# A change to a kernel

A Trainium2 kernel in raw Bass. Each change is traced through the code before it is run; then its result is given, and at the end why.

## The inputs

The reference program's inputs, by name, type and shape:

~~~text
x: float32 [12500, 32]
src: int32 [200000]
dst: int32 [200000]
edge_attr_32: float32 [200000, 32]
edge_attr_4: float32 [200000, 4]
L0_gnn_W1: float32 [32, 64]
L0_gnn_b1: float32 [64]
L0_gnn_W2: float32 [64, 256]
L0_gnn_b2: float32 [256]
L0_gnn_si_w0: float32 [8, 8]
L0_gnn_si_w1: float32 [8, 8]
L1_gnn_eps: float32 [1]
~~~

## The kernel

This version passes the check below. Parts that the changes do not touch are left out, as marked.

~~~python
from contextlib import ExitStack
import numpy as np
import concourse.bass as bass
from concourse import mybir
from concourse.alu_op_type import AluOpType as ALU
F32 = mybir.dt.float32
I32 = mybir.dt.int32
BF16 = mybir.dt.bfloat16
F16 = mybir.dt.float16
ACT = mybir.ActivationFunctionType
AX = mybir.AxisListType
P = 128
N_NODES, D = 12500, 32
N_EDGES, D_EDGE, D_MLP, MUL = 200000, 32, 64, 8
SLOTS = -(-N_NODES // P)
NODES = SLOTS * P
TILES = 8
GROUP = TILES * P
QUAD = TILES // 2 * P
SUBS = P // D_EDGE
SUB = GROUP // SUBS
GROUPS = 2 * -(-N_EDGES // (2 * GROUP))
EDGES = GROUPS * GROUP
PAIRS = GROUPS // 2
WIN = P
W_NUMEL = 4 * MUL * MUL
ALPHA = 0.25
C110 = 1.0 / float(np.sqrt(3.0))
SI_SCALE = 1.0 / float(np.sqrt(MUL))
EPS = 1e-5
TO_INTEGER = 1.5 * 2.0 ** 23
CHUNK = 16
CHUNKS = -(-SLOTS // CHUNK)
PARTS = 3
STEPS = [0, 16, 32, 48, 64, 80, 92, SLOTS]
BANK_SLOTS = 5
OUT_CHUNK = 3 * BANK_SLOTS
OUT_CHUNKS = -(-SLOTS // OUT_CHUNK)
SPLIT = PARTS * D
SPAN = 12
BANK = 512
SLOTS_BANK = -(-SLOTS // 3)
BANK_KEYS = SLOTS_BANK * SPAN
COUNTED = 3 * BANK_KEYS
GATHERED = 6
CTILES = 2 * TILES - GATHERED
SPREAD = CTILES * SPAN
FAR_COL, ANY_COL, BASE_COL, LO_COL = 2, 6, 7, 8
ROW = LO_COL + CTILES + CTILES % 2
PRE = 4
FIRST_PRE = 2
ONLINE = CTILES - PRE
SPOTS = (2, 2, 2, 2, 2, 2)
ROUNDS = 3 * PRE
KEYED = 4
AHEAD = 2
WINDOWS_AT = ONLINE // 2 - 1
ADD_AT = WINDOWS_AT + 2
TURN_AT = WINDOWS_AT - 1
HALVES = [(0, GATHERED // 2), (GATHERED // 2, GATHERED)]
def online_tiles(i):
    return range(CTILES) if isinstance(i, int) and i < FIRST_PRE else range(PRE, CTILES)
def online_before(i):
    if isinstance(i, int) and i < FIRST_PRE:
        return CTILES * i
    return ONLINE * i + FIRST_PRE * PRE
def piece(i, k):
    steps = len(online_tiles(i))
    return range(SLOTS * k // steps, SLOTS * (k + 1) // steps)
def build(nc, x, src, src_gathered, dst_gathered, src_counted, dst_counted, dst_groups, dst_tiles, edge_t, sh, w1, b1, w2, b2, si0, si1, eps, out):
    table_1 = nc.dram_tensor("table_1", (NODES, D), F32).ap()
    table_2 = nc.dram_tensor("table_2", (NODES, SPLIT), BF16).ap()
    pre_table = nc.dram_tensor("pre_table", (PAIRS, P, PRE * COUNTED), BF16).ap()
    group_table = nc.dram_tensor("group_table", (PAIRS * ROW,), I32).ap()
    ctx = ExitStack()
    with ctx:
        def sb(name, shape, dt=F32):
            return ctx.enter_context(nc.sbuf_tensor(name, shape, dt))
        def ps(name, shape):
            return ctx.enter_context(nc.psum_tensor(name, shape, F32))
        def sem(name):
            return ctx.enter_context(nc.semaphore(name))
        x_nm = sb("x_nm", [P, SLOTS, D])
        by_node = lambda ap: ap.rearrange("p (s d) -> p s d", d=D)
        space_nodes = sb("space_nodes", [P, 2 * SLOTS * D])
        space_edges = sb("space_edges", [P, max(CTILES * COUNTED // 2, 5120)])
        h_nm = by_node(space_nodes[:, 0:SLOTS * D])
        scratch = by_node(space_nodes[:, SLOTS * D:])
        counts = [space[:, 0:CTILES * COUNTED // 2].bitcast(BF16)
                  .rearrange("p (t s n) -> p t s n", t=CTILES, n=SPAN)
                  for space in (space_edges, space_nodes)]
        h_split = sb("h_split", [P, SLOTS, SPLIT], BF16)
        part = [h_split[:, :, n * D:(n + 1) * D] for n in range(PARTS)]
        staged = [space_nodes[:, u * PRE * COUNTED // 2:(u + 1) * PRE * COUNTED // 2].bitcast(BF16)
                  .rearrange("p (t n) -> p t n", t=PRE) for u in range(2)]
        taken_split = [0]
        def in_split(n):
            a = taken_split[0]
            taken_split[0] = a + n
            return h_split[:, :, :].rearrange("p s d -> p (s d)").bitcast(F32)[:, a:a + n]
        dst_g = h_split[0:PAIRS, :, :].rearrange("p s d -> p (s d)").bitcast(I32)[:, 0:2 * GROUP]\
            .rearrange("p (j e) -> p j e", j=2)
        stat = sb("stat", [P, 4, SLOTS])
# ... lines 104 to 141 left out
        def in_keys(*shape):
            a, n = taken[0], int(np.prod(shape))
            taken[0] = a + n
            dims = " ".join(f"d{k}" for k in range(len(shape)))
            sizes = {f"d{k}": v for k, v in enumerate(shape)}
            return space_keys[:, a:a + n].rearrange(f"p ({dims}) -> p {dims}", **sizes)
        counted_t = sb("counted_t", [SPLIT, SPREAD])
        counted_sb = [sb(f"counted_sb{u}", [SPREAD, SPLIT]) for u in range(2)]
        tile_iota = sb("tile_iota", [SPREAD, CTILES], I32)
        tile_below = sb("tile_below", [SPREAD, CTILES])
        tile_mask = sb("tile_mask", [SPREAD, CTILES])
        tile_node = sb("tile_node", [SPREAD, CTILES])
        node_in_tile = sb("node_in_tile", [SPREAD, 1])
        column = sb("column", [SPREAD, PAIRS])
        place = [sb(f"place{u}", [SPREAD, WIN]) for u in range(2)]
        z_split = [sb(f"z_split{u}", [P, GATHERED, SPLIT], BF16) for u in range(2)]
        z_fallback = sb("z_fallback", [P, CTILES, SPLIT], BF16)
        idx_fallback = sb("idx_fallback", [P, CTILES], I32)
        idx = [sb(f"idx{j}", [P, TILES], I32) for j in range(2)]
# ... lines 161 to 164 left out
        hid = [space_edges[:, q * QUAD:(q + 1) * QUAD] for q in range(2)]
        onehot = [sb(f"onehot{j}", [P, TILES, WIN]) for j in range(2)]
        msg = [in_keys(TILES, D) for j in range(2)]
        onehot_2 = [oh[:, :, :].rearrange("p t n -> p (t n)")[:, 0:GATHERED * WIN // 2].bitcast(BF16)
                    .rearrange("p (t n) -> p t n", n=WIN) for oh in onehot]
        distance = space_edges[:, 1024:2048].rearrange("p (t n) -> p t n", n=WIN)
        z_v = in_keys(2, 3, TILES // 2, MUL)
        z_s = in_keys(TILES, 2 * MUL)
        v_sh = in_keys(TILES, MUL, 3)
        products_a, products_bc = space_edges[:, 2048:3072], space_edges[:, 3072:5120]
        prod_a = [space_edges[:, 2048 + 512 * q:2560 + 512 * q]
                  .rearrange("p (t o i) -> p t o i", o=MUL, i=2 * MUL) for q in range(2)]
        prod_bc = [space_edges[:, 3072 + 1024 * q:4096 + 1024 * q]
                   .rearrange("p (t c o i) -> p t c o i", c=4, o=MUL, i=MUL) for q in range(2)]
        iota_key_i = h_split[:, :, :].rearrange("p s d -> p (s d)")[:, 4 * GROUP:4 * GROUP + 2 * COUNTED]\
            .bitcast(I32)
        key_tmp = [space_edges[:, 1024 + 1000 * n:1024 + 1000 * n + PAIRS * CTILES] for n in range(2)]
        sums = in_keys(TILES, 4, MUL)
        p_sh = in_keys(TILES, 3, MUL)
        far = sb("far", [P, CTILES])
        onehot_far = [in_split(TILES * WIN).rearrange("p (t n) -> p t n", n=WIN),
                      onehot[0][:, :, :].rearrange("p t n -> p (t n)")[:, GATHERED * WIN // 2:TILES * WIN]
                      .bitcast(BF16).rearrange("p (t n) -> p t n", n=WIN)]
        offset = space_nodes[:, PRE * COUNTED:PRE * COUNTED + PAIRS * CTILES]
        of_tile_sb = offset[0:SPREAD, :].rearrange("p (i t) -> p i t", t=CTILES)
        pre_part = [in_split(PRE * P // 2).bitcast(BF16).rearrange("p (t n) -> p t n", n=P) for u in range(2)]
        pre_key = [in_split(COUNTED // 2).bitcast(BF16) for t in range(PRE)]
        rows_of = [slice(SPLIT, P), slice(0, SPLIT)]
        acc_sb = sb("acc_sb", [P, NODES + WIN])
        acc = [acc_sb[rows_of[k], :] for k in range(2)]
        banks = [ps(f"banks{q}", [P, 3 * BANK]) for q in range(2)]
        w_ps = [b[:, 0:2 * BANK].rearrange("p (t n) -> p t n", n=W_NUMEL) for b in banks]
        ht_ps = [b[:, 2 * BANK:] for b in banks]
        hid_ps = [banks[1][q * D_MLP:(q + 1) * D_MLP, 2 * BANK:] for q in range(2)]
        counts_ps = [b[:, :].rearrange("p (b n) -> p b n", n=BANK) for b in banks]
        nm_ps = [counts_ps[c // 3 % 2][:, c % 3, :] for c in range(len(STEPS) - 1)]
        win_bank = ps("win_bank", [P, BANK])
        win_ps = win_bank[:, 0:WIN]
        counted_win_ps = win_bank[rows_of[1], WIN:2 * WIN]
        last_bank = ps("last_bank", [P, BANK])
        far_ps = [win_bank[rows_of[0], WIN:2 * WIN], win_ps[rows_of[1], :]]
        pre_ps = [banks[0][:, 2 * BANK:2 * BANK + BANK_KEYS], last_bank[:, 0:BANK_KEYS]]
        counted_ps = last_bank[0:SPLIT, 0:SPREAD]
        turned_ps = win_bank[0:SPREAD, 2 * WIN:2 * WIN + SPLIT]
        s_x = sem("s_x")
        s_weights = sem("s_weights")
        s_dst = sem("s_dst")
        s_group_out = sem("s_group_out")
        s_group_in = sem("s_group_in")
        s_si = sem("s_si")
        s_iota = sem("s_iota")
        s_iota_f = sem("s_iota_f")
        s_ident = sem("s_ident")
        s_zero = sem("s_zero")
        s_ones = sem("s_ones")
        s_lo_hi = sem("s_lo_hi")
        s_past = sem("s_past")
        s_w2 = sem("s_w2")
        s_inv = sem("s_inv")
        s_flags = sem("s_flags")
        s_eps = sem("s_eps")
        s_base = sem("s_base")
        s_tables = sem("s_tables")
        s_ln = sem("s_ln")
        s_sq = sem("s_sq")
        s_std = sem("s_std")
        s_h = sem("s_h")
        s_table = [sem("s_table1"), sem("s_table2")]
        s_ht = sem("s_ht")
        s_ht_sb = sem("s_ht_sb")
        s_si_mm = sem("s_si_mm")
        s_x1 = sem("s_x1")
        s_nm = [sem("s_nm1"), sem("s_nm2")]
        s_nm_add = [sem("s_nm_add1"), sem("s_nm_add2")]
        s_x3 = sem("s_x3")
        s_total = sem("s_total")
# ... lines 241 to 288 left out
        s_counts_out = sem("s_counts_out")
        s_counted = sem("s_counted")
        s_counted_t = sem("s_counted_t")
        s_turned = sem("s_turned")
        s_counted_sb = sem("s_counted_sb")
# ... lines 294 to 299 left out
        def _(sp):
# ... lines 301 to 315 left out
            def loads(g, i, j, first):
                if not first:
                    sp.wait_ge(s_z[0][j], 16 * TILES * i)
                sp.dma_start(idx[j][:, :], src[g, :, :]).then_inc(s_idx[0][j], 16)
                if not first:
                    sp.wait_ge(s_hid_mm, 2 * g - 2)
                sp.dma_start(edge_sb[j][:, :], edge_t[g, :, :]).then_inc(s_edge[j], 16)
                if not first:
                    sp.wait_ge(s_msg, g - 1)
                sp.dma_start(sh_sb[j][:, :, :], sh[g, :, :, :]).then_inc(s_sh[j], 16)
# ... lines 326 to 335 left out
            def pre_out(i, u):
                sp.wait_ge(s_pre_staged, ROUNDS * (i - FIRST_PRE + 1))
                sp.dma_start(pre_table[i, :, :], staged[u][:, :, :].rearrange("p t n -> p (t n)"))\
                  .then_inc(s_pre_out, 16)
# ... lines 340 to 356 left out
            for c, (a, b) in enumerate(zip(STEPS, STEPS[1:])):
                sp.wait_ge(s_split, c + 1)
                sp.dma_start(table_2.rearrange("(p s) d -> p s d", s=SLOTS)[:, a:b, :],
                             h_split[:, a:b, :]).then_inc(s_table[1], 16)
            def idx_in(i, u, gathers):
                sp.wait_ge(s_z[1][u], 16 * GATHERED * gathers)
                sp.dma_start(idx[u][:, 0:GATHERED], src_gathered[i, :, :]).then_inc(s_idx[1][u], 16)
            def pre_in(i, u):
                sp.wait_ge(s_counted, i - 1)
                sp.dma_start(counts[u][:, 0:PRE, :, :].rearrange("p t s n -> p (t s n)"),
                             pre_table[i, :, :]).then_inc(s_pre_in[u], 16)
# ... lines 368 to 382 left out
        def _(pool):
            pool.iota(iota_i[:, :], pattern=[[1, P]], base=0, channel_multiplier=0).then_inc(s_iota, 1)
            pool.iota(iota_key_i, pattern=[[1, COUNTED]], base=0, channel_multiplier=0)\
                .then_inc(s_iota, 1)
            pool.iota(tile_iota[:, :], pattern=[[-SPAN, CTILES]], base=0, channel_multiplier=1)\
                .then_inc(s_iota, 1)
            pool.memset(identity[:, :], 0.0).then_inc(s_ident, 1)
# ... lines 390 to 413 left out
            def gather(k, table_dram, z, i, j):
                pool.wait_ge(s_idx[k][j], 16 * (i + 1))
                pool.sem_inc(s_started, 1)
                for t in range(TILES):
                    pool.indirect_dma_start(
                        out=z[j][:, t, :], out_offset=None, in_=table_dram,
                        in_offset=bass.IndirectOffsetOnAxis(ap=idx[j][:, t:t + 1], axis=0),
                    ).then_inc(s_z[k][j], 16)
# ... lines 422 to 428 left out
            for c, (a, b) in enumerate(zip(STEPS, STEPS[1:])):
# ... lines 430 to 433 left out
                pool.tensor_tensor(part[2][:, a:b, :], scratch[:, a:b, :], part[1][:, a:b, :], ALU.subtract)\
                    .then_inc(s_split, 1)
            pool.wait_ge(s_table[1], 16 * (len(STEPS) - 1))
            def fallback(i):
                flag = pool.value_load(table[0:1, i, FAR_COL + 3:FAR_COL + 4], min_val=0, max_val=1)
                with pool.If(flag):
                    rows = pool.value_load(fallback_rows[0:1, bass.ds(i, 1)], min_val=0,
                                           max_val=16 * CTILES * PAIRS)
                    if not isinstance(i, int) or i >= 1:
                        pool.wait_ge(s_win[1], i)
                        pool.sem_inc(s_started, 1)
# ... lines 445 to 453 left out
            def gather_pair(n, u):
                pool.wait_ge(s_idx[1][u], 16 * (n + 1))
                pool.sem_inc(s_started, 1)
                for t in range(GATHERED):
                    pool.indirect_dma_start(
                        out=z_split[u][:, t, :], out_offset=None, in_=table_2,
                        in_offset=bass.IndirectOffsetOnAxis(ap=idx[u][:, t:t + 1], axis=0),
                    ).then_inc(s_z[1][u], 16)
# ... lines 462 to 473 left out
        def _(act):
            def norm(k):
                act.wait_ge(s_ln, 3 * k + 2)
                act.activation(scratch[:, :, :], h_nm[:, :, :], ACT.Square).then_inc(s_sq, 1)
                act.wait_ge(s_ln, 3 * k + 3)
                act.wait_ge(s_eps, 1)
                act.activation(stat[:, 2, :], stat[:, 1, :], ACT.Sqrt, bias=eps_ln[:, :],
                               scale=1.0 / D).then_inc(s_std, 1)
            norm(0)
            for n in range(-(-SLOTS // 4)):
                rows = min(4, SLOTS - 4 * n) * D
                act.wait_ge(s_ht, n + 1)
                if n >= 2:
                    act.wait_ge(s_si_mm, n - 1)
                act.activation(h_t[0:rows, n % 2, :], ht_ps[n % 2][0:rows, 0:P], ACT.Copy,
                               scale=SI_SCALE).then_inc(s_ht_sb, 1)
            act.wait_ge(s_weights, 16 * (SUBS + 4))
            act.wait_ge(s_ones, 2)
            def hidden(g, first):
                for q in range(2):
                    act.wait_ge(s_hid_mm, 2 * g + q + 1)
                    if not first:
                        act.wait_ge(s_w_mm, 2 * g + q - 1)
                    act.activation(hid[q][0:D_MLP, :], hid_ps[q], ACT.Relu,
                                   bias=b1_sb[:, :]).then_inc(s_hid, 1)
            def one_hot(g, j):
                if not (isinstance(g, int) and g == 0):
                    act.wait_ge(s_onehot[0], g)
                for t in range(TILES):
                    act.activation(distance[:, t, :], neg_iota[:, :], ACT.Abs, scale=-1.0,
                                   bias=neg_loc[:, bass.ds(g * TILES + t, 1)]).then_inc(s_distance, 1)
                if not isinstance(g, int) or g >= 2:
                    act.wait_ge(s_win[0], g - 1)
                act.wait_ge(s_distance, TILES * (g + 1))
                act.activation(onehot[j][:, :, :], distance[:, :, :], ACT.Relu, bias=1.0,
                               scale=-1.0).then_inc(s_onehot[0], 1)
            def scaled(g, i, j):
                act.wait_ge(s_z[0][j], 16 * TILES * (i + 1))
                act.wait_ge(s_sh[j], 16 * (i + 1))
                if not (isinstance(g, int) and g == 0):
                    act.wait_ge(s_prod, 2 * g)
                for t in range(TILES):
                    act.activation(z_v[:, t // 4, :, t % 4, :],
                                   z[j][:, t, 0:3 * MUL].rearrange("p (m i) -> p m i", m=3), ACT.Copy,
                                   scale=sh_sb[j][:, t, 0:1]).then_inc(s_scaled, 1)
            def staging(i, u, spot):
                first = sum(SPOTS[0:spot])
                for r in range(first, first + SPOTS[spot]):
                    act.wait_ge(s_pre_mm, ROUNDS * (i - FIRST_PRE) + r + 1)
                    if r == 0 and (not isinstance(i, int) or i >= FIRST_PRE + 2):
                        act.wait_ge(s_pre_out, 16 * (i - FIRST_PRE - 1))
                    t, b = divmod(r, 3)
                    act.activation(staged[u][:, t, b * BANK_KEYS:(b + 1) * BANK_KEYS],
                                   pre_ps[(ROUNDS * u + r) % 2], ACT.Copy).then_inc(s_pre_staged, 1)
            def group(i, u, j):
                pre = not isinstance(i, int) or i >= FIRST_PRE
                hidden(2 * i + j, False)
                if j == 0 and (not isinstance(i, int) or i - 1 >= FIRST_PRE):
                    staging(i - 1, 1 - u, 5)
                if j == 1 and pre:
                    staging(i, u, 2)
                one_hot(2 * i + j, j)
                if pre:
                    staging(i, u, 3 * j)
                    staging(i, u, 3 * j + 1)
                scaled(2 * i + j, i, j)
# ... lines 540 to 554 left out
            with act.Fori(3, PAIRS // 2) as n:
                for u in range(2):
                    for j in range(2):
                        group(2 * n + u, u, j)
            staging(PAIRS - 1, (PAIRS - 1) % 2, 5)
            steps = list(zip(STEPS, STEPS[1:]))
            def deviation(c):
                a, b = steps[c]
                act.wait_ge(s_var, c + 1)
                act.activation(stat[:, 2, a:b], stat[:, 1, a:b], ACT.Sqrt, bias=eps_ln[:, :],
                               scale=1.0 / D).then_inc(s_std, 1)
            def squares(c):
                a, b = steps[c]
                act.wait_ge(s_centered, c + 1)
                act.activation(scratch[:, a:b, :], h_nm[:, a:b, :], ACT.Square).then_inc(s_sq, 1)
            def high(c):
                a, b = steps[c]
                act.wait_ge(s_h, 1 + c + 1)
                act.activation(part[0][:, a:b, :], h_nm[:, a:b, :], ACT.Copy).then_inc(s_high, 1)
            def middle(c):
                a, b = steps[c]
                act.wait_ge(s_rest, c + 1)
                act.activation(part[1][:, a:b, :], scratch[:, a:b, :], ACT.Copy).then_inc(s_middle, 1)
            n_steps = len(steps)
            for c in range(n_steps + 2):
                if 0 <= c - 1 < n_steps:
                    deviation(c - 1)
                if 0 <= c - 2:
                    middle(c - 2)
                if c < n_steps:
                    squares(c)
                if 0 <= c - 1 < n_steps:
                    high(c - 1)
            def counted_out(i):
                act.wait_ge(s_counted, i - 1)
                if not isinstance(i, int) or i >= 3:
                    act.wait_ge(s_turned, i - 2)
                act.activation(counted_t[:, :], counted_ps, ACT.Copy).then_inc(s_counted_t, 1)
            def turned_out(i, u):
                act.wait_ge(s_turned, i - 1)
                if not isinstance(i, int) or i >= 4:
                    act.wait_ge(s_counted_win, i - 3)
                act.activation(counted_sb[u][:, :], turned_ps, ACT.Copy).then_inc(s_counted_sb, 1)
            def counts_out(i, u):
                old = not isinstance(i, int) or i >= 2
                if old:
                    counted_out(i)
                for k, t in enumerate(online_tiles(i)):
                    if k == TURN_AT + 1 and old:
                        turned_out(i, u)
                    act.wait_ge(s_counts_mm, online_before(i) + k + 1)
                    act.activation(
                        counts[u][:, t, :, :].rearrange("p (b s) n -> p b (s n)", b=3),
                        counts_ps[(online_before(i if isinstance(i, int) else FIRST_PRE + u) + k) % 2][:, :, 0:BANK_KEYS],
                        ACT.Copy).then_inc(s_counts_out, 1)
            act.wait_ge(s_w_mm, 2 * GROUPS)
            act.wait_ge(s_onehot[0], GROUPS)
            counts_out(0, 0)
            act.wait_ge(s_x3, n_steps)
            act.wait_ge(s_split, n_steps)
            for i in range(1, 4):
                counts_out(i, i % 2)
            with act.Fori(2, PAIRS // 2) as n:
                for u in range(2):
                    counts_out(2 * n + u, u)
            for u in range(2):
                counted_out(PAIRS + u)
                turned_out(PAIRS + u, u)
        @block.tensor
        def _(pe):
            def far_sums(k, i, j, rows, group):
                flag = pe.value_load(table[0:1, i, FAR_COL + 2 * k + j:FAR_COL + 2 * k + j + 1],
                                     min_val=0, max_val=1)
                with pe.If(flag):
                    done = pe.value_load(far_rounds[k][0:1, bass.ds(group, 1)], min_val=0,
                                         max_val=GROUPS * SLOTS)
                    if k == 1 and j == 1:
                        gathered = pe.value_load(fallback_rows[0:1, bass.ds(i, 1)], min_val=0,
                                                 max_val=16 * CTILES * PAIRS)
                        pe.wait_ge(s_fallback_z, gathered + 16 * CTILES)
                        pe.sem_inc(s_far_done, 1)
                    with pe.Fori(0, SLOTS) as w:
                        pe.wait_ge(s_far_onehot[k], done + w + 1)
                        pe.wait_ge(s_far_acc[k], done + w + 1)
                        tiles = TILES if k == 0 else CTILES if j else GATHERED
                        for t in range(tiles):
                            mm = pe.matmul(far_ps[k], rows[:, t, :], onehot_far[k][:, t, :],
                                           start=(t == 0), stop=(t == tiles - 1))
                        mm.then_inc(s_far_win[k], 1)
                    pe.wait_ge(s_far_acc[k], done + SLOTS + 1)
                    pe.sem_inc(s_far_done, 1)
            def window_sums(k, rows, onehot):
                tiles = GATHERED if k else TILES
                for t in range(tiles):
                    mm = pe.matmul(win_ps[rows_of[k], :], rows[:, t, :], onehot[:, t, :],
                                   start=(t == 0), stop=(t == tiles - 1))
                mm.then_inc(s_win[k], 1)
            def to_node_major():
                for c, (a, b) in enumerate(zip(STEPS, STEPS[1:])):
                    if c >= 6:
                        pe.wait_ge(s_nm_add[0], c - 5)
                    for s in range(a, b):
                        mm = pe.transpose(nm_ps[c][:, (s - a) * D:(s - a + 1) * D], acc[0][:, s:NODES:SLOTS],
                                          identity[rows_of[0], rows_of[0]])
                    mm.then_inc(s_nm[0], 1)
            def parts_to_node_major():
                for c in range(OUT_CHUNKS):
                    if c >= 2:
                        pe.wait_ge(s_nm_add[1], c - 1)
                    for s in range(c * OUT_CHUNK, min((c + 1) * OUT_CHUNK, SLOTS)):
                        b, n = divmod(s % OUT_CHUNK, BANK_SLOTS)
                        mm = pe.transpose(counts_ps[c % 2][:, b, n * SPLIT:(n + 1) * SPLIT],
                                          acc[1][:, s:NODES:SLOTS], identity[rows_of[1], rows_of[1]])
                    mm.then_inc(s_nm[1], 1)
            pe.wait_ge(s_ident, 2)
            pe.wait_ge(s_h, 1)
            pe.wait_ge(s_si, 16 * (P // MUL))
            n_fours = -(-SLOTS // 4)
            def self_product(n):
                rows = min(4, SLOTS - 4 * n) * D
                c = n // 4
                nm = w_ps[c % 2][:, 0:2, :].rearrange("p a d -> p (a d)")
                pe.wait_ge(s_ht_sb, n + 1)
                if n % 4 == 0 and c >= 2:
                    pe.wait_ge(s_x1, c - 1)
                pe.matmul(nm[:, (n % 4) * P:(n % 4) * P + rows], h_t[0:rows, n % 2, :],
                          si_sb[0:rows, 0:rows], start=True, stop=True).then_inc(s_si_mm, 1)
# ... lines 682 to 693 left out
            def hidden(g, i, j, first):
                pe.wait_ge(s_edge[j], 16 * (i + 1))
                for q in range(2):
                    if first:
                        pe.wait_ge(s_ht_sb, n_fours)
                    else:
                        pe.wait_ge(s_hid, 2 * g + q - 1)
                    for b in range(2):
                        mm = pe.matmul(hid_ps[q][:, b * SUB:(b + 1) * SUB],
                                       w1_sb[:, 2 * q + b, :], edge_sb[j][:, :], start=True, stop=True)
                    mm.then_inc(s_hid_mm, 1)
            def pre_counts(i, u, spot):
                first = sum(SPOTS[0:spot])
                for r in range(first, first + SPOTS[spot]):
                    t, b = divmod(r, 3)
                    pe.wait_ge(s_pre_keyed, (PRE + 1) * (i - FIRST_PRE) + t + 2)
                    if not (isinstance(i, int) and i == FIRST_PRE and r < 2):
                        pe.wait_ge(s_pre_staged, ROUNDS * (i - FIRST_PRE) + r - 1)
                    pe.matmul(pre_ps[(ROUNDS * u + r) % 2], pre_part[u][:, t, :],
                              pre_key[t][:, b * BANK_KEYS:(b + 1) * BANK_KEYS],
                              start=True, stop=True).then_inc(s_pre_mm, 1)
            def weights(i, u, j, first):
                g = 2 * i + j
                for q in range(2):
                    if q == 1 and (not isinstance(i, int) or i >= FIRST_PRE):
                        pre_counts(i, u, 3 * j)
                    pe.wait_ge(s_hid, 2 * g + q + 1)
# ... lines 721 to 724 left out
                    for t in range(4):
                        mm = pe.matmul(w_ps[q][:, t, :], hid[q][:, t * P:(t + 1) * P], w2_sb[:, :],
                                       start=True, stop=True)
                    mm.then_inc(s_w_mm, 1)
            def trip(i, u):
                pre = not isinstance(i, int) or i >= FIRST_PRE
                for j in range(2):
                    g = 2 * i + j
                    weights(i, u, j, isinstance(i, int) and g == 0)
                    if not (isinstance(i, int) and g == GROUPS - 1):
                        hidden(g + 1, i + j, 1 - j, False)
                    if pre:
                        pre_counts(i, u, 3 * j + 1)
                    if not (isinstance(i, int) and g == 0):
                        pe.wait_ge(s_msg, g)
                        pe.wait_ge(s_onehot[0], g)
                        far_sums(0, i if j else i - 1, 1 - j, msg[1 - j], g - 1)
                        if not (isinstance(i, int) and g == 1):
                            pe.wait_ge(s_acc[0], g - 1)
                        window_sums(0, msg[1 - j], onehot[1 - j])
                    if pre:
                        pre_counts(i, u, 3 * j + 2)
            hidden(0, 0, 0, True)
            pe.wait_ge(s_tables, 4)
            for i in range(4):
                trip(i, i % 2)
            with pe.Fori(2, PAIRS // 2 - 1) as n:
                for u in range(2):
                    trip(2 * n + u, u)
            for i in (PAIRS - 2, PAIRS - 1):
                trip(i, i % 2)
            pe.wait_ge(s_msg, GROUPS)
            pe.wait_ge(s_onehot[0], GROUPS)
            far_sums(0, PAIRS - 1, 1, msg[1], GROUPS - 1)
            pe.wait_ge(s_acc[0], GROUPS - 1)
            window_sums(0, msg[1], onehot[1])
            pe.wait_ge(s_acc[0], GROUPS)
            pe.wait_ge(s_pre_staged, ROUNDS * (PAIRS - FIRST_PRE))
            to_node_major()
            def counted_sums(i, u, k):
                if k == 0:
                    pe.wait_ge(s_counts_out, online_before(i))
                    if isinstance(i, int):
                        if i - 1 >= FIRST_PRE:
                            pe.wait_ge(s_pre_in[1 - u], 16 * ((i - 1) // 2))
                    elif u == 0:
                        pe.wait_ge(s_pre_in[1], 8 * i - 16)
                    else:
                        pe.wait_ge(s_pre_in[0], 8 * i - 8)
                    if not isinstance(i, int) or i >= 2:
                        pe.wait_ge(s_counted_t, i - 1)
                for s in piece(i, k):
                    mm = pe.matmul(counted_ps.rearrange("d (t n) -> d t n", n=SPAN), h_split[:, s, :],
                                   counts[1 - u][:, :, s, :],
                                   start=(s == 0), stop=(s == SLOTS - 1))
                if k == len(online_tiles(i)) - 1:
                    mm.then_inc(s_counted, 1)
            def turned(i):
                pe.wait_ge(s_counted_t, i - 1)
                pe.wait_ge(s_acc[1], i)
                if not isinstance(i, int) or i >= 3:
                    pe.wait_ge(s_counted_acc, i - 2)
                pe.transpose(turned_ps, counted_t[:, :], identity[0:SPLIT, 0:SPLIT]).then_inc(s_turned, 1)
            def counted_window(i, u):
                pe.wait_ge(s_counted_sb, i - 1)
                pe.wait_ge(s_place, i - 1)
                pe.matmul(counted_win_ps, counted_sb[u][:, :], place[u][:, :], start=True, stop=True)\
                  .then_inc(s_counted_win, 1)
            def second_layer(i, n, u):
                phase = online_before(i if isinstance(i, int) else FIRST_PRE + u)
                for k in range(len(online_tiles(i))):
                    tile, b4 = online_before(i) + k, (phase + k) % KEYED
                    if k == 0:
                        flag = pe.value_load(table[0:1, i, ANY_COL:ANY_COL + 1], min_val=0, max_val=1)
                    pe.wait_ge(s_keyed, 2 * (tile + 1))
                    if not (isinstance(i, int) and tile < 2):
                        pe.wait_ge(s_counts_out, tile - 1)
                    for b in range(3):
                        mm = pe.matmul(counts_ps[(phase + k) % 2][:, b, 0:BANK_KEYS], is_part[b4][:, :],
                                       is_key[b4][:, b * BANK_KEYS:(b + 1) * BANK_KEYS],
                                       start=True, stop=True)
                    mm.then_inc(s_counts_mm, 1)
                    if not isinstance(i, int) or i >= 1:
                        counted_sums(i, u, k)
                    if k == TURN_AT and (not isinstance(i, int) or i >= 2):
                        turned(i)
                    if k == WINDOWS_AT:
                        pe.wait_ge(s_z[1][u], 16 * GATHERED * (n + 1))
                        pe.wait_ge(s_onehot[1], len(HALVES) * (i + 1))
                        if not isinstance(i, int) or i >= 1:
                            pe.wait_ge(s_acc[1], i)
                        if not isinstance(i, int) or i >= 3:
                            pe.wait_ge(s_counted_acc, i - 2)
                        if not isinstance(i, int) or i >= 2:
                            pe.wait_ge(s_counted_sb, i - 1)
                        with pe.If(flag):
                            far_sums(1, i, 0, z_split[u], 2 * i)
                            far_sums(1, i, 1, z_fallback, 2 * i + 1)
                        window_sums(1, z_split[u], onehot_2[u])
                        if not isinstance(i, int) or i >= 2:
                            counted_window(i, u)
            pe.wait_ge(s_nm_add[0], len(STEPS) - 1)
            pe.wait_ge(s_hid, 2 * GROUPS)
            pe.wait_ge(s_split, len(STEPS) - 1)
            for i in range(4):
                second_layer(i, i // 2, i % 2)
            with pe.Fori(2, PAIRS // 2) as n:
                for u in range(2):
                    second_layer(2 * n + u, n, u)
            for k in range(ONLINE):
                counted_sums(PAIRS, 0, k)
            turned(PAIRS)
            pe.wait_ge(s_counted_acc, PAIRS - 2)
            counted_window(PAIRS, 0)
            pe.wait_ge(s_counted_acc, PAIRS - 1)
            pe.wait_ge(s_counted_t, PAIRS)
            pe.transpose(turned_ps, counted_t[:, :], identity[0:SPLIT, 0:SPLIT]).then_inc(s_turned, 1)
            counted_window(PAIRS + 1, 1)
            pe.wait_ge(s_counted_acc, PAIRS)
            parts_to_node_major()
        @block.vector
        def _(dve):
            def norm(k):
                dve.tensor_reduce(stat[:, 0, :], x_nm[:, :, :], AX.X, ALU.add).then_inc(s_ln, 1)
                dve.wait_ge(s_ln, 3 * k + 1)
                dve.scalar_tensor_tensor(
                    out=h_nm[:, :, :], in0=stat[:, 0, :].unsqueeze(2).broadcast_to([P, SLOTS, D]),
                    scalar=-1.0 / D, in1=x_nm[:, :, :], op0=ALU.mult, op1=ALU.add).then_inc(s_ln, 1)
                dve.wait_ge(s_sq, k + 1)
                dve.tensor_reduce(stat[:, 1, :], scratch[:, :, :], AX.X, ALU.add).then_inc(s_ln, 1)
                dve.wait_ge(s_std, k + 1)
                dve.reciprocal(stat[:, 3, :], stat[:, 2, :]).then_inc(s_inv, 1)
                dve.wait_ge(s_inv, k + 1)
                dve.scalar_tensor_tensor(
                    out=h_nm[:, :, :], in0=h_nm[:, :, :], scalar=0.0,
                    in1=stat[:, 3, :].unsqueeze(2).broadcast_to([P, SLOTS, D]),
                    op0=ALU.max, op1=ALU.mult).then_inc(s_h, 1)
            for k in range(2):
                dve.sem_inc(s_far_acc[k], 1)
                dve.sem_inc(s_far_win[k], 1)
            dve.memset(eps_ln[:, :], EPS).then_inc(s_eps, 1)
            dve.memset(ones_row[:, :], 1.0).then_inc(s_eps, 1)
            for q in range(2):
# ... lines 868 to 876 left out
            dve.wait_ge(s_lo_hi, 2)
            dve.scalar_tensor_tensor(out=past[:, :], in0=lo_hi[:, :, 1], scalar=float(-WIN),
                                     in1=lo_hi[:, :, 0], op0=ALU.add, op1=ALU.subtract)\
               .then_inc(s_past, 1)
# ... lines 881 to 900 left out
            dve.scalar_tensor_tensor(out=tile_past[:, CTILES:CTILES + 1], in0=counted_lo_hi[:, 1, :],
                                     scalar=float(SPAN - WIN), in1=counted_lo_hi[:, 0, :],
                                     op0=ALU.add, op1=ALU.subtract).then_inc(s_past, 1)
            dve.wait_ge(s_past, 2)
            dve.tensor_reduce(tile_past[:, CTILES + 1:], tile_past[:, 0:CTILES + 1], AX.X, ALU.max)\
               .then_inc(s_past, 1)
            dve.wait_ge(s_past, 3)
            dve.tensor_scalar(base_flag[:, FAR_COL + 3:FAR_COL + 4], tile_past[:, CTILES + 1:], float(SPAN),
                              None, ALU.is_ge).then_inc(s_base, 1)
            dve.wait_ge(s_base, 6)
# ... lines 911 to 960 left out
            def far_windows(k, i, j, group):
                flag = dve.value_load(table[0:1, i, FAR_COL + 2 * k + j:FAR_COL + 2 * k + j + 1],
                                      min_val=0, max_val=1)
                with dve.If(flag):
# ... lines 965 to 967 left out
                    away = far[:, 0:tiles]
                    if k == 1 and j == 1:
                        nodes = dst_c[:, bass.ds(i * CTILES, CTILES)]
                        dve.tensor_scalar(away, key[:, bass.ds(i * CTILES, CTILES)], -1.0, None,
                                          ALU.is_le).then_inc(s_far_dst[k], 1)
                    else:
                        at = i if k else group
                        nodes = dst_i[:, bass.ds(at * tiles, tiles)]
                        dve.tensor_scalar(away, neg_loc[:, bass.ds(at * tiles, tiles)],
                                          float(-WIN), None, ALU.is_le).then_inc(s_far_dst[k], 1)
                    dve.drain()
                    dve.scalar_tensor_tensor(out=away, in0=nodes, scalar=1.0,
# ... lines 980 to 982 left out
                    with dve.Fori(0, SLOTS) as w:
                        dve.drain()
                        dve.wait_ge(s_far_win[k], done + w + 1)
                        dve.tensor_tensor(
                            onehot_far[k][:, 0:tiles, :],
                            neg_iota[:, :].unsqueeze(1).broadcast_to([P, tiles, WIN]),
                            away.unsqueeze(2).broadcast_to([P, tiles, WIN]),
                            ALU.is_equal).then_inc(s_far_onehot[k], 1)
                        dve.drain()
                        dve.tensor_scalar(away, away, float(WIN), None, ALU.add)
                        dve.wait_ge(s_far_win[k], done + w + 2)
                        window = acc[k][:, bass.ds(w * WIN, WIN)]
                        dve.tensor_tensor(window, window, far_ps[k], ALU.add)\
                           .then_inc(s_far_acc[k], 1)
                    dve.wait_ge(s_far_acc[k], done + SLOTS + 1)
                    dve.sem_inc(s_far_done, 1)
            def accumulate(k, i, j, done, group, first):
                if not first:
                    dve.wait_ge(s_acc[k], done)
                far_windows(k, i, j, group)
                base = dve.value_load(table[0:1, i, j:j + 1], min_val=0, max_val=NODES - 1)
                def add():
                    dve.wait_ge(s_win[k], done + 1)
                    window = acc[k][:, bass.ds(base, WIN)]
                    dve.tensor_tensor(window, window, win_ps[rows_of[k], :], ALU.add)\
                       .then_inc(s_acc[k], 1)
                return add
            def messages(g, i, j, first):
                out_m, zz, s = msg[j], z[j], sh_sb[j]
# ... lines 1012 to 1051 left out
                if not first:
                    dve.wait_ge(s_p_sh, g)
                    dve.wait_ge(s_msg, g)
                if not isinstance(g, int) or g >= 2:
                    dve.wait_ge(s_win[0], g - 1)
                dve.wait_ge(s_prod_bc, 4 * (g + 1))
# ... lines 1058 to 1061 left out
                dve.tensor_reduce(out_m[:, :, 3 * MUL:],
                                  products_a.rearrange("p (t o i) -> p t o i", o=MUL, i=2 * MUL),
                                  AX.X, ALU.add).then_inc(s_sum_a, 1)
                add = None if isinstance(g, int) and g == 0 else \
                    accumulate(0, i if j else i - 1, 1 - j, g - 1, g - 1, isinstance(g, int) and g == 1)
                dve.wait_ge(s_sum_bc, g + 1)
                dve.tensor_tensor(
# ... lines 1069 to 1080 left out
            def columns():
                dve.tensor_scalar(tile_below[:, :], tile_iota[:, :], float(SPAN), None, ALU.is_lt)
                dve.drain()
                dve.scalar_tensor_tensor(out=tile_mask[:, :], in0=tile_iota[:, :], scalar=0.0,
                                         in1=tile_below[:, :], op0=ALU.is_ge, op1=ALU.mult)
                dve.drain()
                dve.tensor_tensor(tile_node[:, :], tile_iota[:, :], tile_mask[:, :], ALU.mult)
                dve.tensor_tensor(of_tile_sb[:, :, :], table[0:SPREAD, :, LO_COL:LO_COL + CTILES],
                                  tile_mask[:, :].unsqueeze(1).broadcast_to([SPREAD, PAIRS, CTILES]), ALU.mult)
                dve.drain()
                dve.tensor_reduce(node_in_tile[:, :], tile_node[:, :], AX.X, ALU.add)
                dve.tensor_reduce(column[:, :], of_tile_sb[:, :, :], AX.X, ALU.add)
                dve.drain()
                dve.scalar_tensor_tensor(out=column[:, :], in0=column[:, :], scalar=node_in_tile[:, :],
                                         in1=table[0:SPREAD, :, BASE_COL], op0=ALU.add, op1=ALU.subtract)\
                   .then_inc(s_column, 1)
            def key_steps(g):
                dve.wait_ge(s_keys, 2 * g)
                if g == 0:
# ... lines 1100 to 1103 left out
                    dve.wait_ge(s_keys, 1)
                    dve.scalar_tensor_tensor(out=keys, in0=keys, scalar=float(SPAN), in1=offset,
                                             op0=ALU.mult, op1=ALU.add).then_inc(s_keys, 1)
                if g == 1:
                    dve.scalar_tensor_tensor(out=keys, in0=offset, scalar=float(SPAN + 1), in1=keys,
                                             op0=ALU.is_lt, op1=ALU.mult).then_inc(s_keys, 1)
                    dve.wait_ge(s_keys, 3)
# ... lines 1111 to 1114 left out
                if g == 2:
                    dve.scalar_tensor_tensor(out=keys, in0=offset, scalar=float(WIN), in1=keys,
                                             op0=ALU.is_lt, op1=ALU.mult).then_inc(s_keys, 1)
                    dve.wait_ge(s_keys, 5)
                    dve.tensor_scalar(keys, keys, -1.0, None, ALU.add).then_inc(s_keys, 1)
            dve.wait_ge(s_source, 1)
            def pre_keyed(i, u, half):
                starts = [min(s for s in range(6) if sum(SPOTS[0:s + 1]) > 3 * t) for t in range(PRE)]
                if half == 0:
                    if not isinstance(i, int) or i >= FIRST_PRE + 2:
                        dve.wait_ge(s_pre_mm, ROUNDS * (i - FIRST_PRE - 1))
                    dve.tensor_tensor(
# ... lines 1127 to 1129 left out
                for t in range(PRE):
                    if (starts[t] >= 2) == bool(half):
                        if not isinstance(i, int) or i >= FIRST_PRE + 1:
                            dve.wait_ge(s_pre_mm, ROUNDS * (i - FIRST_PRE - 1) + 3 * (t + 1))
                        dve.tensor_scalar(pre_key[t], iota_key[:, :], key[:, bass.ds(i * CTILES + t, 1)],
# ... lines 1135 to 1150 left out
            def add_parts():
                for c in range(OUT_CHUNKS):
# ... lines 1153 to 1159 left out
                    for n in pieces:
                        m = min(BANK_SLOTS, b - a - n)
                        dve.tensor_reduce(
                            total[:, n:n + m, :],
                            counts_ps[c % 2][:, n // BANK_SLOTS, 0:m * SPLIT]
                            .rearrange("p (s r d) -> p s d r", r=PARTS, d=D),
                            AX.X, ALU.add).then_inc(s_total, 1)
                    dve.wait_ge(s_total, 3 * c + len(pieces))
                    dve.tensor_tensor(x_nm[:, a:b, :], x_nm[:, a:b, :], total[:, 0:b - a, :], ALU.add)\
                       .then_inc(s_nm_add[1], 1)
            steps = list(zip(STEPS, STEPS[1:]))
            n_steps = len(steps)
            def add_nm(c):
                a, b = steps[c]
                dve.wait_ge(s_nm[0], c + 1)
                nm = nm_ps[c][:, 0:(b - a) * D].rearrange("p (s d) -> p s d", d=D)
                dve.tensor_tensor(x_nm[:, a:b, :], x_nm[:, a:b, :], nm, ALU.add).then_inc(s_nm_add[0], 1)
            def mean(c):
                a, b = steps[c]
                dve.wait_ge(s_nm_add[0], c + 1)
                dve.tensor_reduce(stat[:, 0, a:b], x_nm[:, a:b, :], AX.X, ALU.add).then_inc(s_mean, 1)
            def center(c):
                a, b = steps[c]
                dve.wait_ge(s_mean, c + 1)
                dve.scalar_tensor_tensor(
                    out=h_nm[:, a:b, :], in0=stat[:, 0, a:b].unsqueeze(2).broadcast_to([P, b - a, D]),
                    scalar=-1.0 / D, in1=x_nm[:, a:b, :], op0=ALU.mult, op1=ALU.add).then_inc(s_centered, 1)
            def variance(c):
                a, b = steps[c]
                dve.wait_ge(s_sq, 1 + c + 1)
                dve.tensor_reduce(stat[:, 1, a:b], scratch[:, a:b, :], AX.X, ALU.add).then_inc(s_var, 1)
            def inverse(c):
                a, b = steps[c]
                dve.wait_ge(s_std, 1 + c + 1)
                dve.reciprocal(stat[:, 3, a:b], stat[:, 2, a:b]).then_inc(s_inv, 1)
            def scaled(c):
                a, b = steps[c]
                dve.wait_ge(s_inv, 1 + c + 1)
                dve.scalar_tensor_tensor(
                    out=h_nm[:, a:b, :], in0=h_nm[:, a:b, :], scalar=0.0,
                    in1=stat[:, 3, a:b].unsqueeze(2).broadcast_to([P, b - a, D]),
                    op0=ALU.max, op1=ALU.mult).then_inc(s_h, 1)
            def residual(c):
                a, b = steps[c]
                dve.wait_ge(s_h, 1 + c + 1)
                dve.scalar_tensor_tensor(
                    out=x_nm[:, a:b, :], in0=h_nm[:, a:b, :], scalar=one_plus_eps[:, :],
                    in1=x_nm[:, a:b, :], op0=ALU.mult, op1=ALU.add).then_inc(s_x3, 1)
# ... lines 1208 to 1229 left out
            def one_hot(i, u, q):
                a, b = HALVES[q]
                if isinstance(i, int) and i == 0:
                    dve.wait_ge(s_tables, 5)
                if q == 0 and not isinstance(i, int):
                    dve.wait_ge(s_win[1], i - 1)
                dve.tensor_tensor(
                    onehot_2[u][:, a:b, :],
                    neg_iota[:, :].unsqueeze(1).broadcast_to([P, b - a, WIN]),
                    neg_loc[:, bass.ds(i * GATHERED + a, b - a)].unsqueeze(2).broadcast_to([P, b - a, WIN]),
                    ALU.is_equal).then_inc(s_onehot[1], 1)
            def keyed(i, u, k):
                tiles = online_tiles(i)
                if k >= len(tiles):
                    i, u, k = i + 1, 1 - u, k - len(tiles)
                phase = online_before(i if isinstance(i, int) else FIRST_PRE + u)
                tile, b4, column_of = online_before(i) + k, (phase + k) % KEYED, CTILES * i + online_tiles(i)[k]
                if not (isinstance(i, int) and tile < KEYED):
                    dve.wait_ge(s_counts_mm, tile - KEYED + 1)
                dve.tensor_scalar(is_part[b4][:, :], iota_part[:, :], src_part[:, bass.ds(column_of, 1)],
                                  None, ALU.is_equal).then_inc(s_keyed, 1)
                dve.tensor_scalar(is_key[b4], iota_key[:, :], key[:, bass.ds(column_of, 1)],
                                  None, ALU.is_equal).then_inc(s_keyed, 1)
            def place_counted(i, u):
                if not isinstance(i, int) or i >= 4:
                    dve.wait_ge(s_counted_win, i - 3)
                dve.tensor_scalar(place[u][:, :], iota_part[0:SPREAD, :],
                                  column[:, bass.ds(i - 2, 1)], None, ALU.is_equal).then_inc(s_place, 1)
            def add_gathered(i, base):
                dve.wait_ge(s_win[1], i + 1)
                window = acc[1][:, bass.ds(base, WIN)]
                dve.tensor_tensor(window, window, win_ps[rows_of[1], :], ALU.add).then_inc(s_acc[1], 1)
            def add_counted(i, base):
                dve.wait_ge(s_counted_win, i - 1)
                window = acc[1][:, bass.ds(base, WIN)]
                dve.tensor_tensor(window, window, counted_win_ps, ALU.add).then_inc(s_counted_acc, 1)
            def base_of(i, j):
                return dve.value_load(table[0:1, i, j:j + 1], min_val=0, max_val=NODES - 1)
            def second_layer(i, u):
                old = not isinstance(i, int) or i >= 2
                for t in range(len(online_tiles(i))):
                    keyed(i, u, t + AHEAD)
                    if isinstance(i, int) and i == 0 and t < n_steps:
                        residual(t)
                    if t < len(HALVES):
                        one_hot(i, u, t)
                    if t == 0 and old:
                        place_counted(i, u)
                    if t == WINDOWS_AT + 1:
                        with dve.If(flag):
                            if not isinstance(i, int) or i >= 3:
                                dve.wait_ge(s_counted_acc, i - 2)
                            if not isinstance(i, int) or i >= 1:
                                dve.wait_ge(s_acc[1], i)
                            far_windows(1, i, 0, 2 * i)
                            far_windows(1, i, 1, 2 * i + 1)
                    if t == ADD_AT:
                        if not isinstance(i, int) or i >= 3:
                            dve.wait_ge(s_counted_acc, i - 2)
                        if old:
                            dve.wait_ge(s_counted_win, i - 1)
                        add_gathered(i, gathered_base)
                        if old:
                            dve.wait_ge(s_acc[1], i + 1)
                            add_counted(i, counted_base)
                    if t == 0:
                        flag = dve.value_load(table[0:1, i, ANY_COL:ANY_COL + 1], min_val=0, max_val=1)
                    if t == ADD_AT - 2:
                        gathered_base = base_of(i, 0)
                    if t == ADD_AT - 1 and old:
                        counted_base = base_of(i - 2, BASE_COL)
# ... lines 1301 to 1318 left out
FEATURES = np.concatenate([MUL + np.arange(3 * MUL).reshape(MUL, 3).T.ravel(), np.arange(MUL)])
def weight_order():
    cols = np.arange(W_NUMEL).reshape(4, MUL, MUL)
    w_000, w_011, w_101, w_110 = (c.T for c in cols)
    return np.concatenate([np.concatenate([w_000, w_110], axis=1).ravel(), w_011.ravel(), w_101.ravel()])
def kernel(x, src, dst, edge_attr_32, edge_attr_4, L0_gnn_W1, L0_gnn_b1, L0_gnn_W2, L0_gnn_b2,
# ... lines 1325 to 1327 left out
    def padded(a, n, value=0):
        a = np.asarray(a)
        out = np.full((n,) + a.shape[1:], value, a.dtype)
        out[:a.shape[0]] = a
        return out
    order = weight_order()
    src_p, dst_p = padded(src, EDGES), padded(dst, EDGES, N_NODES)
    def counted(a):
        return a.reshape(PAIRS, 2 * TILES, P)[:, GATHERED:].transpose(2, 0, 1).reshape(P, PAIRS * CTILES)
    def gathered(a):
        return a.reshape(PAIRS, 2 * GROUP)[:, 0:GATHERED * P].reshape(PAIRS, P, GATHERED)
# ... lines 1339 to 1360 left out
    for name, a in arrays.items():
        a = np.ascontiguousarray(a)
        ins[f"in_{name}"] = a
        args.append(nc.dram_tensor(f"in_{name}", a.shape, mybir.dt.from_np(a.dtype),
                                   kind="ExternalInput").ap())
    args.append(nc.dram_tensor("out_nodes", (P, SLOTS, D), F32, kind="ExternalOutput").ap())
# ... lines 1367 to 1373 left out
~~~

## The check

Each version is built for the chip and then run in the instruction-level simulator with its race detector on. The run must end, and the outputs must be finite and agree with the reference within bounds. A version can fail by a data race, a semaphore race, a deadlock, NaN or inf, wrong values, a read of memory that it has not written, or a refusal by the build. The simulator fills memory that was never written with NaN and refuses most reads of bytes that still belong to an earlier tile.

## Change 1, to the kernel above

~~~diff
--- before.py
+++ after.py
@@ -204,7 +204,7 @@
         last_bank = ps("last_bank", [P, BANK])
         far_ps = [win_bank[rows_of[0], WIN:2 * WIN], win_ps[rows_of[1], :]]
         pre_ps = [banks[0][:, 2 * BANK:2 * BANK + BANK_KEYS], last_bank[:, 0:BANK_KEYS]]
-        counted_ps = last_bank[0:SPLIT, 0:SPREAD]
+        counted_ps = [last_bank[0:SPLIT, u * WIN:u * WIN + SPREAD] for u in range(2)]
         turned_ps = win_bank[0:SPREAD, 2 * WIN:2 * WIN + SPLIT]
         s_x = sem("s_x")
         s_weights = sem("s_weights")
@@ -585,11 +585,11 @@
                     squares(c)
                 if 0 <= c - 1 < n_steps:
                     high(c - 1)
-            def counted_out(i):
+            def counted_out(i, u):
                 act.wait_ge(s_counted, i - 1)
                 if not isinstance(i, int) or i >= 3:
                     act.wait_ge(s_turned, i - 2)
-                act.activation(counted_t[:, :], counted_ps, ACT.Copy).then_inc(s_counted_t, 1)
+                act.activation(counted_t[:, :], counted_ps[u], ACT.Copy).then_inc(s_counted_t, 1)
             def turned_out(i, u):
                 act.wait_ge(s_turned, i - 1)
                 if not isinstance(i, int) or i >= 4:
@@ -598,7 +598,7 @@
             def counts_out(i, u):
                 old = not isinstance(i, int) or i >= 2
                 if old:
-                    counted_out(i)
+                    counted_out(i, u)
                 for k, t in enumerate(online_tiles(i)):
                     if k == TURN_AT + 1 and old:
                         turned_out(i, u)
@@ -618,7 +618,7 @@
                 for u in range(2):
                     counts_out(2 * n + u, u)
             for u in range(2):
-                counted_out(PAIRS + u)
+                counted_out(PAIRS + u, u)
                 turned_out(PAIRS + u, u)
         @block.tensor
         def _(pe):
@@ -771,10 +771,10 @@
                         pe.wait_ge(s_pre_in[1], 8 * i - 16)
                     else:
                         pe.wait_ge(s_pre_in[0], 8 * i - 8)
-                    if not isinstance(i, int) or i >= 2:
-                        pe.wait_ge(s_counted_t, i - 1)
+                    if not isinstance(i, int) or i >= 3:
+                        pe.wait_ge(s_counted_t, i - 2)
                 for s in piece(i, k):
-                    mm = pe.matmul(counted_ps.rearrange("d (t n) -> d t n", n=SPAN), h_split[:, s, :],
+                    mm = pe.matmul(counted_ps[1 - u].rearrange("d (t n) -> d t n", n=SPAN), h_split[:, s, :],
                                    counts[1 - u][:, :, s, :],
                                    start=(s == 0), stop=(s == SLOTS - 1))
                 if k == len(online_tiles(i)) - 1:
~~~

### Trace

1. The hunks, in order.
   - Hunk 1 makes `counted_ps` a list of two views of `last_bank`, on partitions 0:SPLIT.
   - Hunk 2 gives `counted_out` a `u` and reads `counted_ps[u]`.
   - Hunk 3 passes `u` from `counts_out`.
   - Hunk 4 passes it in the tail loop.
   - Hunk 5 weakens the PE wait from `s_counted_t >= i - 1` for i >= 2 to `>= i - 2` for i >= 3, and writes `counted_ps[1 - u]`.

2. Constants. P = 128, TILES = 8, GATHERED = 6, so CTILES = 10, SPAN = 12 and SPREAD = 120. SPLIT = 96. SLOTS = 98, BANK_KEYS = 33*12 = 396, GROUPS = 196, PAIRS = 98. PRE = 4, ONLINE = 6, WINDOWS_AT = 2, TURN_AT = 1, ADD_AT = 4. The new views are columns 0:120 and 128:248 of a 512-column fp32 bank. They are in bounds and share no byte. Both lie in one 2 KiB bank, on quadrants 0, 1 and 2.

3. Is the same half written and read? In trip i PE writes half 1-u.
   - Trip 1 (u=1) writes half 0 and raises `s_counted` to 1. `counted_out(2, 0)` waits for 1 and reads half 0.
   - Trip 2 writes half 1, and `counted_out(3, 1)` reads half 1.
   - A middle trip, i = 50 (u=0), writes half 1, and `counted_out(51, 1)` reads it.
   - In the tail, trip 97 (u=1) writes half 0 and `counted_out(98, 0)` reads it. `counted_sums(98, 0, k)` writes half 1 and `counted_out(99, 1)` reads it.
   
   Parity holds because PAIRS is even and both Fori bodies unroll u over 0 and 1.

4. Can PE overwrite a half before its read? Trip i reuses the half of trip i-2, which `counted_out(i - 1)` reads. The first `counted_out` is i = 2 and gives `s_counted_t` = 1, so `counted_out(i - 1)` brings it to i-2. The new line `pe.wait_ge(s_counted_t, i - 2)` waits for exactly that. Trip 3 waits for 1, the read of half 0. Trip 2 is the first user of half 1 in this phase. Earlier `pre_ps[1]` reads of the same bank are closed by `pe.wait_ge(s_pre_staged, ROUNDS * (PAIRS - FIRST_PRE))`. Byte for byte the halves are protected.

5. Do the accumulate bits survive? By the Trainium skill's PSUM page, a first matmul clears the bits of the whole bank on the quadrants it touches, not the data. Trip i's `start=(s == 0)` thus clears the bits of the other half. That group ended with s = 97 in trip i-1, earlier in the same PE order, and nothing accumulates to it again. Its data stays, so values are intact.

6. The removed wait had another effect: before, PE did not write `last_bank` in trip i until `counted_out(i)` had finished reading it. Does anything else still order those two? Take i = 2. `online_before(2)` = 6*2 + 2*4 = 20.
   - PE, k = 0: the counts matmuls wait for `s_keyed >= 42` (from DVE) and `s_counts_out >= 19`. Then `counted_sums(2, 0, 0)` waits for `s_counts_out >= 20`. The `s_pre_in` line is skipped, since i-1 = 1 is below FIRST_PRE, and the `s_counted_t` line is now skipped for i = 2. It then writes half 1 for s in range(0, 16).
   - ACT: copy number 20 (last of trip 1) increments `s_counts_out` to 20. The next instruction is `counted_out(2, 0)`, waiting for `s_counted >= 1`. PE completed that in trip 1, before its trip 2 instructions. ACT then reads half 0.

7. So the 20th copy releases PE's write, and ACT's next instruction is the read. Neither waits on the other. Could DVE carry the order? `keyed` waits on `s_counts_mm`, and `place_counted` waits on `s_counted_win` only from i = 4. The keys for tile 20 are issued AHEAD and do not depend on `counted_out(2)`. No path exists there.

8. Where does an order come back? For k = 1 the counts matmul waits for `s_counts_out >= 20`, still before any trip 2 copy; `counted_sums` k = 1 writes s 16..31. `turned(2)` at k = TURN_AT = 1 waits for `s_counted_t >= 1`, but only after those writes. So PE writes of pieces 0 and 1 are both unordered with ACT's read of 120 columns.

9. A loop trip, i = 50 (u=0): PE waits for `s_counts_out >= 308`, `s_pre_in[1] >= 384` (from SP) and `s_counted_t >= 48`. `counted_out(50)` is what makes it 49. SP's `pre_in` line waits on `s_counted`, a PE count. The read by `counted_out(50)` of half 0 is again unordered with writes to half 1. The tail trip 98 waits for 96 and has the same gap against `counted_out(98)`.

10. Do disjoint columns excuse it? The Trainium skill's PSUM page says that two different engines on one bank and one 32-partition quadrant at once raise a collision, also on disjoint columns, with wrong data for the reader. Here TensorE writes partitions 0-95 and ScalarE reads partitions 0-95 of `last_bank`. Quadrants do not separate them, unlike `hid_ps`, whose two halves lie at partitions 0-63 and 64-127.

11. Does the rest of the code guard banks as well as bytes? In `win_bank`, `turned` waits for `s_acc[1] >= i` although `turned_ps` shares no column with `win_ps`. The DVE add waits for `s_counted_win` before `add_gathered`. Those waits keep engines apart within a bank, which `last_bank` now lacks.

12. Remaining places. `counted_t` is still protected by `act.wait_ge(s_turned, i - 2)`. `s_counted` and `s_counted_t` have one incrementing engine each, so no wait can be met by another source. Only a wait was loosened, so no cycle arises. The ScalarE read and the TensorE fp32 write are legal operands. The left-out lines of `far_windows` and `pre_keyed` do not lie between the two accesses.

13. Weighing: addresses, parity, bits and reuse all hold. The fault met first is the PSUM bank conflict on `last_bank`, at trip 2, between `counted_sums(2, 0, 0)` and `counted_out(2, 0)`. Both are released at nearly the same moment, so overlap is very likely, and it recurs each trip. The forecast is a reported race through a bank conflict. The remaining doubt is whether the detector flags disjoint columns of one bank.

Verdict before the run: it fails with a data race (chance of passing: 10 in 100).

### Result

The version failed with a data race.

~~~text
PsumBankConflict: PSUM bank conflict (core 0): PE WRITE(last_bank) and the earlier Activation READ(last_bank) both use PSUM bank 7, partitions 0-31, and nothing orders them: the earlier instruction is Activation instruction #4952 and engine PE is only synchronized with Activation instructions through #4951.
Prior Instruction I-2204 : ACT Activation wait:S[s_counted]>=1 out=[dt.float32@counted_t_set:[[120, 96], [1, 120]]] in=[dt.float32@last_bank_set:[[512, 96], [1, 120]], 0, 1, 0] func=ActivationFunctionType.Copy  update:S[s_counted_t]++1
Current Instruction I-4657 :  PE Matmult wait:S[s_counts_out]>=20 out=[dt.float32@last_bank_set+128:[[512, 96], [1, 120]]] in=[dt.bfloat16@space_nodes_set:[[12544, 128], [1188, 10], [1, 12]], dt.bfloat16@h_split_set:[[9408, 128], [1, 96]]] start_tensor_calc=True stop_tensor_calc=False tile_size=(128, 128) tile_position=(0, 0) 
~~~

## Why change 1 failed

Another version passed the same check. Against the failing version (the hunks that bear on the fault; 6 others are left out):

~~~diff
--- before.py
+++ after.py
@@ -204,7 +204,7 @@
         last_bank = ps("last_bank", [P, BANK])
         far_ps = [win_bank[rows_of[0], WIN:2 * WIN], win_ps[rows_of[1], :]]
         pre_ps = [banks[0][:, 2 * BANK:2 * BANK + BANK_KEYS], last_bank[:, 0:BANK_KEYS]]
-        counted_ps = [last_bank[0:SPLIT, u * WIN:u * WIN + SPREAD] for u in range(2)]
+        counted_ps = last_bank[0:SPLIT, 0:SPREAD]
         turned_ps = win_bank[0:SPREAD, 2 * WIN:2 * WIN + SPLIT]
         s_x = sem("s_x")
         s_weights = sem("s_weights")
@@ -762,7 +762,7 @@
             pe.wait_ge(s_pre_staged, ROUNDS * (PAIRS - FIRST_PRE))
             to_node_major()
             def counted_sums(i, u, k):
-                if k == 0:
+                if k == 1:
                     pe.wait_ge(s_counts_out, online_before(i))
                     if isinstance(i, int):
                         if i - 1 >= FIRST_PRE:
@@ -771,10 +771,10 @@
                         pe.wait_ge(s_pre_in[1], 8 * i - 16)
                     else:
                         pe.wait_ge(s_pre_in[0], 8 * i - 8)
-                    if not isinstance(i, int) or i >= 3:
-                        pe.wait_ge(s_counted_t, i - 2)
+                    if not isinstance(i, int) or i >= 2:
+                        pe.wait_ge(s_counted_t, i - 1)
                 for s in piece(i, k):
-                    mm = pe.matmul(counted_ps[1 - u].rearrange("d (t n) -> d t n", n=SPAN), h_split[:, s, :],
+                    mm = pe.matmul(counted_ps.rearrange("d (t n) -> d t n", n=SPAN), h_split[:, s, :],
                                    counts[1 - u][:, :, s, :],
                                    start=(s == 0), stop=(s == SLOTS - 1))
                 if k == len(online_tiles(i)) - 1:
~~~

In `counted_sums` the change weakened `pe.wait_ge(s_counted_t, i - 1)` to `pe.wait_ge(s_counted_t, i - 2)` for i >= 3 and dropped it for i = 2. The two halves of `counted_ps` share no byte, but both lie in `last_bank`, on partitions 0-95.

At i = 2, `online_before(2)` is 20. ACT's copy number 20 raises `s_counts_out` to 20, and its next work is `counted_out(2, 0)`, the read I-2204, which waits only for `s_counted` >= 1. PE's first write of `counted_sums(2, 0, 0)`, I-4657 at offset 128, waits for `s_counts_out` >= 20. PE is therefore synchronized through Activation instruction #4951, while the read is #4952.

The repair restores `if not isinstance(i, int) or i >= 2:` with `pe.wait_ge(s_counted_t, i - 1)`, so `counted_out(i)` finishes before the first write. This is a cure, and it makes the second half needless. The guarded waits also move to k = 1. The sums then presumably start there too, though that line is among the hunks left out. This gives ACT a tile's time for the read; it adds no order of its own, since the counts matmul at k = 1 still waits only for `s_counts_out` >= 20.

The deciding rule is in the message and in the Trainium skill's PSUM page: two engines on one bank and quadrant must be ordered, disjoint columns included. That page reports a hardware error and wrong data for the reader when such accesses overlap, so on a chip the kernel would be at risk of both whenever they do (not run).

The trace in hindsight. Step 6 found the pair and steps 7 and 8 showed that nothing orders it: the write waits for `s_counts_out` >= 20, and the read is ACT's next instruction after that copy. Step 10 supplied the bank rule.

Recounted: 20 and 42 in step 6, s 16..31 in step 8, and 308, 384, 48 and 49 in step 9 all hold.

Step 13's "overlap is very likely" is an estimate; the message shows missing order, not timing. Step 12 spoke of left-out lines that it could not see, though nothing rested on them. The result settles step 13's doubt: the checker does flag disjoint columns of one bank. The loop and tail trips of step 9 were not reached in the run.

To carry over. When a PSUM buffer is doubled inside one bank and a wait is relaxed to match, check every TensorE write against the other engine's read by bank and 32-partition quadrant, not by columns.
